# A change to a kernel

A Trainium2 kernel in Tile for eight cores. Each change is traced through the code before it is run; then its result is given, and at the end why.

## The inputs

From the reference program:

~~~python
kernel_name = 'mk_adj_resnorm_d1_adj_r2_68ea5c'
_drawn_inputs = setup_float32
def setup_float32(seed: int=0):
    np.random.seed(seed)
    _w = jnp.asarray
    def _rec_inputs():
        import jax
        import jax.numpy as jnp
        _gk = jax.random.key(0)
        x = -0.0005207 + 1.001 * jax.random.normal(jax.random.fold_in(_gk, 1), (4096, 128), jnp.float32)
        _a = jax.random.bernoulli(jax.random.fold_in(_gk, 2), 0.000976562, (4096, 4096))
        _a = jnp.logical_or(_a, jnp.eye(4096, dtype=bool))
        _af = _a.astype(jnp.float32)
        adj = _af
        return (x, adj)
    x, adj = _rec_inputs()
    def _L0_gnn_setup():
        import jax, jax.numpy as jnp
        import numpy as np
        N = 4096
        D_IN = 128
        D_OUT = 128
        key = jax.random.key(0)
        k_x, k_a, k_w, k_bias = jax.random.split(key, 4)
        x = jax.random.normal(k_x, (N, D_IN), dtype=jnp.float32)
        A_shape = jax.random.randint(k_a, (N, N), 0, 2).astype(jnp.float32)
        A_shape = A_shape.at[jnp.arange(N), jnp.arange(N)].set(1.0)
        lim = 1.0 / np.sqrt(D_IN)
        W = jax.random.uniform(k_w, (D_OUT, D_IN), jnp.float32, -lim, lim)
        bias = jax.random.uniform(k_bias, (D_OUT,), jnp.float32, -lim, lim)
        b = jnp.ones((1,), dtype=jnp.float32)
        return {'x': x, 'A_shape': A_shape, 'W': W, 'bias': bias, 'b': b}
    _L0_gnn_all = _L0_gnn_setup()
    _L0_gnn_in = {k: v for k, v in _L0_gnn_all.items() if k in ('W', 'bias', 'b')}
    del _L0_gnn_all
    return {'x': x, 'adj': adj, 'L0_gnn_W': _L0_gnn_in['W'], 'L0_gnn_bias': _L0_gnn_in['bias'], 'L0_gnn_b': _L0_gnn_in['b']}
def setup_float32(seed=0):
    import zlib
    import numpy as np
    out = dict(_drawn_inputs(seed))
    spreads = {}
    factors = {}
    for name, (base, spread) in spreads.items():
        noise = np.random.default_rng([zlib.crc32(name.encode()), seed]).standard_normal(out[name].shape)
        drawn = base * np.exp(spread * noise) if base else spread * noise
        out[name] = jnp.asarray(drawn.astype(out[name].dtype))
    for name, factor in factors.items():
        out[name] = (out[name] * factor).astype(out[name].dtype)
    return out
def setup_inputs():
    return {k: jnp.asarray(v).astype(jnp.bfloat16) for k, v in setup_float32(0).items()}
~~~

## The kernel

This version passes the check below.

~~~python
from concourse import bass, mybir
import concourse.masks as masks
from concourse.libnrt import PhysicalAddress, get_dma_mask_from_physical, logical_to_physical_core_id
F32 = mybir.dt.float32
I32 = mybir.dt.int32
BF = mybir.dt.bfloat16
ACT = mybir.ActivationFunctionType
ALU = mybir.AluOpType
AX = mybir.AxisListType
N, D, P, B = 4096, 128, 128, 512
DW = D + 2
POOL, SP = mybir.EngineType.Pool, mybir.EngineType.SP
def input_shard_spec():
    return {}
def _route(arm, rank):
    base = arm.logical - arm.logical % 8
    pa = PhysicalAddress.from_phys(logical_to_physical_core_id(base + rank, arm.node_id_4), node_id=arm.node_id_4)
    return pa
def _mask(src, dst):
    return get_dma_mask_from_physical(src.phys, dst.phys)
ORDER = """
S0 at0 th0 xt2 at1 xe2 ex0 S1 th1 e2_0 e1_0 ex1 et0 S2 es0 at2 th2 e2_1 oj0 e1_1 xt3 ex2 S3 oc0 xe3 et1 th3 e1_2
av0 e2_2 at3 ex3 S4 es1 at4 th4 e2_3 et2 e1_3 oj1 ex4 es2 S5 oc1 X1 av1 th5 e1_4 et3 e2_4 oj2 ex5 es3 S6 oc2 at5 th6
et4 e1_5 xt4 ex6 S7 es4 oj3 xe4 th7 e2_6 at6 oc3 X2 av2 ex7 e1_6 S8 et6 th8 oj4 es6 av4 ex8 oc4 S9 av3 th9 at7 oj6
ex9 e1_7 av5 oc6 X3 W1 ra1 at8 at9 e1_8 av6 W2 ra2 e1_9 av7 av8 W3 ra3 av9
""".split()
STEPS = [(1, 0), (1, 1), (2, 0), (2, 1), (3, 0), (0, 0), (3, 1), (0, 1), (4, 0), (4, 1)]
LAST = {1: 1, 2: 3, 3: 6}
def kernel(tc, ins, outs):
    nc = tc.nc
    x, adj, W, bias, b = ins["x"], ins["adj"], ins["L0_gnn_W"], ins["L0_gnn_bias"], ins["L0_gnn_b"]
    out = outs[0]
    pid = nc.sync.partition_id()
    off = [nc.sync.snap(((pid + k) % 8) * B) for k in range(5)]
    with (
        tc.sbuf_pool(name="const", bufs=1) as cp,
        tc.sbuf_pool(name="work", bufs=4) as wp,
        tc.psum_pool(name="ps_s", bufs=1) as ps_s,
        tc.psum_pool(name="ps_a", bufs=2) as ps_a,
        tc.psum_pool(name="ps_e", bufs=1) as ps_e,
        tc.psum_pool(name="ps_o", bufs=1) as ps_o,
        tc.manual_schedule(engines={mybir.EngineType.PE, mybir.EngineType.Activation, mybir.EngineType.DVE,
                                    mybir.EngineType.Pool, mybir.EngineType.SP}),
    ):
        bb = cp.tile([P, 1], BF, name="bb")
        wt = cp.tile([P, D], BF, name="wt")
        bias_r = cp.tile([1, D], BF, name="bias_r")
        ones_r = cp.tile([1, P], BF, name="ones_r")
        xN = cp.tile([P, 4, DW], BF, name="xN")
        xI = cp.tile([P, 4, D], BF, name="xI")
        xq = {k: cp.tile([P, 4, D], BF, name=f"xq{k}") for k in (1, 2)}
        x1 = {k: cp.tile([P, 4, DW], BF, name=f"x1_{k}") for k in (1, 2, 3, 4)}
        x1[0] = xN
        aIJ = {k: cp.tile([P, 4, B], BF, name=f"aij{k}") for k in range(5)}
        aJI = {k: cp.tile([P, 4, B], BF, name=f"aji{k}") for k in (1, 2, 3)}
        eps = cp.tile([P, 1], F32, name="eps")
        warm = cp.tile([P, B], BF, name="warm")
        idf = cp.tile([P, P], F32, name="idf")
        idb = cp.tile([P, P], BF, name="idb")
        bs = cp.tile([P, 1], F32, name="bs")
        def rows(k):
            return x[bass.ds(off[k], B), :].rearrange("(p t) d -> p t d", t=4)
        def load_ij(k):
            nc.sync.dma_start(
                out=aIJ[k][:],
                in_=adj[bass.ds(off[0], B), bass.ds(off[k], B)].rearrange("(t p) j -> p t j", p=P))
        def load_ji(k):
            nc.sync.dma_start(
                out=aJI[k][:],
                in_=adj[bass.ds(off[k], B), bass.ds(off[0], B)].rearrange("(p t) j -> p t j", t=4))
        nc.scalar.preload_act_table(ACT.Sqrt)
        nc.scalar.dma_start(out=bb[:], in_=b[:].partition_broadcast(P))
        nc.gpsimd.memset(warm[:], 0.0)
        nc.gpsimd.memset(xN[:, :, D:DW], 1.0)
        for k in (1, 2, 3, 4):
            nc.gpsimd.memset(x1[k][:, :, D:DW], 1.0)
        nc.gpsimd.memset(eps[:], 1e-5)
        nc.gpsimd.memset(ones_r[:], 1.0)
        nc.sync.dma_start(out=xN[:, :, 0:D], in_=x[bass.ds(off[0], B), :].rearrange("(t p) d -> p t d", p=P))
        nc.sync.dma_start(out=xq[1][:], in_=rows(1))
        nc.sync.dma_start(out=xq[2][:], in_=rows(2))
        load_ij(1)
        load_ji(1)
        nc.sync.dma_start(out=x1[1][:, :, 0:D], in_=rows(1))
        nc.sync.dma_start(out=x1[3][:, :, 0:D], in_=rows(3))
        load_ij(2)
        load_ji(2)
        nc.sync.dma_start(out=x1[2][:, :, 0:D], in_=rows(2))
        nc.sync.dma_start(out=x1[4][:, :, 0:D], in_=rows(4))
        load_ij(3)
        load_ji(3)
        load_ij(0)
        load_ij(4)
        nc.sync.dma_start(out=xI[:], in_=rows(0))
        nc.sync.dma_start(out=wt[:], in_=W[:, :])
        nc.sync.dma_start(out=bias_r[:], in_=bias[:].rearrange("(o d) -> o d", o=1))
        masks.make_identity(nc, idf[:])
        wps = ps_e.tile([P, B], F32, name="oj")
        for _ in range(9):
            nc.tensor.matmul(out=wps[:], lhsT=warm[:, 0:P], rhs=warm[:], start=True, stop=True)
        nc.vector.tensor_copy(out=idb[:], in_=idf[:])
        nc.vector.tensor_scalar(out=bs[:], in0=bb[:], scalar1=0.125, scalar2=None, op0=ALU.mult)
        ss = cp.tile([P, 12], F32, name="ss")
        nrm = cp.tile([P, 12], F32, name="nrm")
        rn = cp.tile([P, 12], F32, name="rn")
        junk = cp.tile([P, D], BF, name="junk")
        junk2 = cp.tile([P, D], BF, name="junk2")
        xnN = cp.tile([P, 4, D], BF, name="xnN")
        xnq = {k: cp.tile([P, 4, D], BF, name=f"xnq{k}") for k in (2, 3, 4)}
        xnT = {k: cp.tile([P, 4, P], BF, name=f"xnT{k}") for k in range(5)}
        ownT = cp.tile([P, 4, P], BF, name="ownT")
        def sq(src, c, eng):
            for t in ((0, 1) if eng == "a" else (2, 3)):
                if eng == "a":
                    nc.scalar.activation(out=junk[:], in_=src[:, t, 0:D], func=ACT.Square,
                                         accum_out=ss[:, c + t:c + t + 1])
                else:
                    nc.vector.scalar_tensor_tensor(out=junk2[:], in0=src[:, t, 0:D], scalar=1.0, in1=src[:, t, 0:D],
                                                   op0=ALU.mult, op1=ALU.mult, accum_out=ss[:, c + t:c + t + 1])
        sq(xN, 0, "a")
        sq(xN, 0, "v")
        nc.scalar.activation(out=nrm[:, 0:4], in_=ss[:, 0:4], func=ACT.Sqrt)
        sq(xq[1], 4, "a")
        sq(xq[1], 4, "v")
        pt1 = ps_a.tile([P, 4, P], BF, name="at")
        for t in range(4):
            nc.tensor.transpose(out=pt1[:, t], in_=xq[1][:, t], identity=idb[:])
        sq(xq[2], 8, "a")
        nc.vector.reciprocal(out=rn[:, 0:4], in_=nrm[:, 0:4])
        pt0 = ps_a.tile([P, 4, P], BF, name="at")
        for t in range(4):
            nc.vector.tensor_scalar(out=xnN[:, t], in0=xN[:, t, 0:D], scalar1=rn[:, t:t + 1], scalar2=None,
                                    op0=ALU.mult)
            nc.tensor.transpose(out=pt0[:, t], in_=xnN[:, t], identity=idb[:])
        nc.vector.tensor_scalar(out=ownT[:], in0=pt0[:], scalar1=bs[:, 0:1], scalar2=None, op0=ALU.mult)
        sq(xq[2], 8, "v")
        nc.scalar.activation(out=nrm[:, 4:12], in_=ss[:, 4:12], func=ACT.Sqrt)
        nc.scalar.preload_act_table_set("exp_and_others")
        nc.vector.tensor_copy(out=xnT[1][:], in_=pt1[:])
        nc.vector.reciprocal(out=rn[:, 4:12], in_=nrm[:, 4:12])
        nc.vector.tensor_copy(out=xnT[0][:], in_=pt0[:])
        for t in range(4):
            nc.vector.tensor_scalar(out=xnq[2][:, t], in0=xq[2][:, t], scalar1=rn[:, 8 + t:9 + t], scalar2=None,
                                    op0=ALU.mult)
        def prep(k):
            s2 = wp.tile([P, 4, D], F32, name="sq")
            sk = cp.tile([P, 4], F32, name=f"sk{k}")
            rk = cp.tile([P, 4], F32, name=f"rk{k}")
            t1 = cp.tile([P, 4], F32, name=f"t1{k}")
            xs = x1[k][:, :, 0:D]
            nc.gpsimd.tensor_tensor(out=s2[:], in0=xs, in1=xs, op=ALU.mult)
            w = D
            while w > 1:
                w //= 2
                o = s2[:, :, 0:w] if w > 1 else sk[:].unsqueeze(2)
                nc.gpsimd.tensor_tensor(out=o, in0=s2[:, :, 0:w], in1=s2[:, :, w:2 * w], op=ALU.add)
            nc.gpsimd.tensor_scalar(out=rk[:].bitcast(I32), in0=sk[:].bitcast(I32), scalar1=-0.5,
                                    scalar2=float(0x5F3759DF), op0=ALU.mult, op1=ALU.add)
            for _ in range(3):
                nc.gpsimd.tensor_tensor(out=t1[:], in0=rk[:], in1=rk[:], op=ALU.mult)
                nc.gpsimd.tensor_tensor(out=t1[:], in0=t1[:], in1=sk[:], op=ALU.mult)
                nc.gpsimd.tensor_scalar(out=t1[:], in0=t1[:], scalar1=-0.5, scalar2=1.5, op0=ALU.mult, op1=ALU.add)
                nc.gpsimd.tensor_tensor(out=rk[:], in0=rk[:], in1=t1[:], op=ALU.mult)
            nc.gpsimd.tensor_tensor(out=xnq[k][:], in0=xs, in1=rk[:].unsqueeze(2).to_broadcast([P, 4, D]),
                                    op=ALU.mult)
        prep(3)
        prep(4)
        acc = [ps_o.tile([P, 2, DW], F32, name=f"acc{a}") for a in range(2)]
        send = {k: cp.tile([P, 4, DW], BF, name=f"send{k}") for k in (1, 2, 3)}
        recv = {k: cp.tile([P, 4, DW], BF, name=f"recv{k}") for k in (1, 2, 3)}
        first = [True, True]
        def accumulate(it, lhsT, rhs):
            a = it // 2
            nc.tensor.matmul(out=acc[a][:, it % 2], lhsT=lhsT, rhs=rhs, start=first[a], stop=True,
                             skip_group_check=True)
            first[a] = False
        T = {}
        def op_S(n):
            k, half = STEPS[n]
            T["s", n] = s = ps_s.tile([P, 2, B], F32, name="s")
            for h in range(2):
                nc.tensor.matmul(out=s[:, h], lhsT=xnT[k][:, 2 * half + h],
                                 rhs=ownT[:].rearrange("p t q -> p (t q)"), start=True, stop=True)
        def op_th(n):
            k, half = STEPS[n]
            s = T.pop(("s", n))
            T["tt", n] = tt = wp.tile([P, 2, B], F32, name="tt")
            if k == 1:
                for h in range(2):
                    c = 4 + 2 * half + h
                    nc.scalar.activation(out=tt[:, h], in_=s[:, h], func=ACT.Tanh, scale=rn[:, c:c + 1])
            else:
                nc.scalar.activation(out=tt[:], in_=s[:], func=ACT.Tanh)
        def op_ex(n):
            tt = T.pop(("tt", n))
            T["g", n] = g = wp.tile([P, 2, B], BF, name="g")
            nc.scalar.activation(out=g[:], in_=tt[:], func=ACT.Exp, scale=8.0)
        def op_at(n):
            k, half = STEPS[n]
            T["at", n] = at = ps_a.tile([P, 2, 4, P], BF, name="at")
            for h in range(2):
                jt = 2 * half + h
                for it in range(4):
                    src = aIJ[k][:, it, jt * P:(jt + 1) * P] if k == 0 else \
                        aIJ[k][:, it].rearrange("p (q t) -> p t q", t=4)[:, jt]
                    nc.tensor.transpose(out=at[:, h, it], in_=src, identity=idb[:])
        def op_e1_(n):
            at = T.pop(("at", n))
            T["e1", n] = e1 = wp.tile([P, 2, B], BF, name="e1")
            nc.vector.tensor_tensor(out=e1[:], in0=T["g", n][:], in1=at[:].rearrange("p h t q -> p h (t q)"),
                                    op=ALU.mult)
        def op_av(n):
            k, half = STEPS[n]
            e1 = T.pop(("e1", n))
            for pr in range(2):
                for h in range(2):
                    ev = e1[:, h].rearrange("p (q t) -> p t q", t=4)
                    for it in (2 * pr, 2 * pr + 1):
                        accumulate(it, ev[:, it], x1[k][:, 2 * half + h])
        def op_e2_(n):
            k, half = STEPS[n]
            T["e2", n] = e2 = wp.tile([P, 2, B], BF, name="e2")
            nc.vector.tensor_tensor(out=e2[:], in0=T["g", n][:], in1=aJI[k][:, 2 * half:2 * half + 2], op=ALU.mult)
        def op_et(n):
            e2 = T.pop(("e2", n))
            T["et", n] = et = ps_e.tile([P, 2, 4, P], BF, name="et")
            for h in range(2):
                for it in range(4):
                    nc.tensor.transpose(out=et[:, h, it], in_=e2[:, h, it * P:(it + 1) * P], identity=idb[:])
        def op_es(n):
            et = T.pop(("et", n))
            T["ets", n] = ets = wp.tile([P, 2, 4, P], BF, name="ets")
            nc.vector.tensor_copy(out=ets[:].rearrange("p h t q -> p (h t q)").bitcast(F32),
                                  in_=et[:].rearrange("p h t q -> p (h t q)").bitcast(F32))
        def op_oj(n):
            ets = T.pop(("ets", n))
            T["oj", n] = oj = ps_e.tile([P, 2, DW], F32, name="oj")
            for h in range(2):
                for it in range(4):
                    nc.tensor.matmul(out=oj[:, h], lhsT=ets[:, h, it], rhs=xN[:, it],
                                     start=(h == 0 and it == 0), stop=True, skip_group_check=True)
        def op_oc(n):
            k, half = STEPS[n]
            nc.vector.tensor_copy(out=send[k][:, 2 * half:2 * half + 2], in_=T.pop(("oj", n))[:])
        def op_xt(k):
            T["xt", k] = pt = ps_a.tile([P, 4, P], BF, name="at")
            for q in range(4):
                nc.tensor.transpose(out=pt[:, q], in_=xnq[k][:, q], identity=idb[:])
        def op_xe(k):
            nc.vector.tensor_copy(out=xnT[k][:], in_=T.pop(("xt", k))[:])
        every = cp.tile([P, 2, 8, 2 * D], BF, name="every")
        mine = cp.tile([P, 2, 2 * D], BF, name="mine")
        outv = out.rearrange("(r p t) d -> p r (t d)", r=8, t=4)
        cc_cm = tc.collective(replica_groups=[list(range(8))],
                              shared_outs=[recv[1][:], recv[2][:], recv[3][:], every[:, 0], every[:, 1]], sems=5)
        with cc_cm as cc:
            def op_X(k):
                for arm in tc.SwitchCoreId([POOL], n=128):
                    dst = _route(arm, (arm.logical % 8 + k) % 8)
                    cc.remote_dma(recv[k][:], send[k][:], remote_sem=cc.sems[k - 1], pid=dst.pnc,
                                  routing_id=dst.rid, dma_engine_mask=_mask(arm.pa, dst))
            def op_W(k):
                for arm in tc.SwitchCoreId([POOL], n=128):
                    src = _route(arm, (arm.logical % 8 - k) % 8)
                    cc.wait_inc(cc.sems[k - 1], _mask(src, arm.pa).bit_count(), acquire=[recv[k][:]])
            def op_ra(k):
                for it in range(4):
                    accumulate(it, idb[:], recv[k][:, it])
            fns = dict(S=op_S, th=op_th, ex=op_ex, at=op_at, e1_=op_e1_, av=op_av, e2_=op_e2_, et=op_et, es=op_es,
                       oj=op_oj, oc=op_oc, xt=op_xt, xe=op_xe, X=op_X, W=op_W, ra=op_ra)
            for tok in ORDER:
                cut = -1
                fns[tok[:cut]](int(tok[cut:]))
            nc.scalar.preload_act_table(ACT.Sqrt)
            wp_ = ps_a.tile([P, P], BF, name="at")
            nc.tensor.transpose(out=wp_[:], in_=wt[:], identity=idb[:])
            wT = cp.tile([P, D], BF, name="wT")
            nc.scalar.copy(out=wT[:], in_=wp_[:])
            y = ps_s.tile([P, 2, B], F32, name="s")
            rs = cp.tile([P, 2, 2], F32, name="rs")
            st = cp.tile([P, 4, 6], F32, name="st")
            mv = cp.tile([P, 4, 2], F32, name="mv")
            sd = cp.tile([P, 2, 2], F32, name="sd")
            rstd = cp.tile([P, 2, 2], F32, name="rstd")
            for a in range(2):
                for q in range(2):
                    nc.tensor.matmul(out=y[:, a, q * D:(q + 1) * D], lhsT=idb[:], rhs=xI[:, 2 * a + q],
                                     start=(q == 0), stop=True, skip_group_check=True)
                    nc.tensor.matmul(out=y[:, a, q * D:(q + 1) * D], lhsT=ones_r[:], rhs=bias_r[:],
                                     start=False, stop=True, skip_group_check=True)
            us, ups = [], []
            for a in range(2):
                nc.vector.reciprocal(out=rs[:, a], in_=acc[a][:, :, D])
                u = wp.tile([P, 2, D], BF, name="u")
                nc.vector.tensor_tensor(out=u[:], in0=acc[a][:, :, 0:D],
                                        in1=rs[:, a].unsqueeze(2).to_broadcast([P, 2, D]), op=ALU.mult)
                up = ps_a.tile([P, 2, P], BF, name="at")
                for q in range(2):
                    nc.tensor.transpose(out=up[:, q], in_=u[:, q], identity=idb[:])
                uT = wp.tile([P, 2, P], BF, name="uT")
                nc.scalar.copy(out=uT[:], in_=up[:])
                for q in range(2):
                    nc.tensor.matmul(out=y[:, a, q * D:(q + 1) * D], lhsT=uT[:, q], rhs=wT[:], start=False,
                                     stop=True, skip_group_check=True)
            for a in range(2):
                for q in range(2):
                    t = 2 * a + q
                    nc.vector.bn_stats(out=st[:, t], in_=y[:, a, q * D:(q + 1) * D])
                    nc.vector.bn_aggr(out=mv[:, t], in_=st[:, t])
                nc.scalar.activation(out=sd[:, a], in_=mv[:, 2 * a:2 * a + 2, 1], func=ACT.Sqrt, bias=eps[:])
                nc.vector.reciprocal(out=rstd[:, a], in_=sd[:, a])
                for q in range(2):
                    t = 2 * a + q
                    nc.vector.tensor_scalar(out=mine[:, a, q * D:(q + 1) * D], in0=y[:, a, q * D:(q + 1) * D],
                                            scalar1=mv[:, t, 0:1], scalar2=rstd[:, a, q:q + 1],
                                            op0=ALU.subtract, op1=ALU.mult)
                for arm in tc.SwitchCoreId([POOL, SP], n=128):
                    rk = arm.logical % 8
                    if rk:
                        dst = _route(arm, 0)
                        cc.remote_dma(every[:, a, rk], mine[:, a], remote_sem=cc.sems[3 + a],
                                      pid=dst.pnc, routing_id=dst.rid, dma_engine_mask=_mask(arm.pa, dst))
                    else:
                        tot = sum(_mask(_route(arm, s), arm.pa).bit_count() for s in range(1, 8))
                        cc.wait_inc(cc.sems[3 + a], tot, acquire=[every[:, a]])
                        c0 = slice(a * 2 * D, (a + 1) * 2 * D)
                        nc.sync.dma_start(out=outv[:, 0, c0], in_=mine[:, a])
                        nc.sync.dma_start(out=outv[:, 1:8, c0], in_=every[:, a, 1:8])
~~~

## The check

Each version is built for the chip and then run in the instruction-level simulator with its race detector on. The run must end, and the outputs must be finite and agree with the reference within bounds. A version can fail by a data race, a semaphore race, a deadlock, NaN or inf, wrong values, a read of memory that it has not written, or a refusal by the build. The simulator fills memory that was never written with NaN and refuses most reads of bytes that still belong to an earlier tile. Tile gives a tile its slot at its first write; tiles of one tag take their slots in the order in which the code first writes them, while other ready work may be reordered; a deadlock over slots is found when the kernel is built.

## Change 1, to the kernel above

~~~diff
--- before.py
+++ after.py
@@ -19,13 +19,12 @@
 def _mask(src, dst):
     return get_dma_mask_from_physical(src.phys, dst.phys)
 ORDER = """
-S0 at0 th0 xt2 at1 xe2 ex0 S1 th1 e2_0 e1_0 ex1 et0 S2 es0 at2 th2 e2_1 oj0 e1_1 xt3 ex2 S3 oc0 xe3 et1 th3 e1_2
-av0 e2_2 at3 ex3 S4 es1 at4 th4 e2_3 et2 e1_3 oj1 ex4 es2 S5 oc1 X1 av1 th5 e1_4 et3 e2_4 oj2 ex5 es3 S6 oc2 at5 th6
-et4 e1_5 xt4 ex6 S7 es4 oj3 xe4 th7 e2_6 at6 oc3 X2 av2 ex7 e1_6 S8 et6 th8 oj4 es6 av4 ex8 oc4 S9 av3 th9 at7 oj6
-ex9 e1_7 av5 oc6 X3 W1 ra1 at8 at9 e1_8 av6 W2 ra2 e1_9 av7 av8 W3 ra3 av9
+S0 at0 at1 th0 ex0 S1 th1 e1_0 e2_0 xt2 ex1 av0 xe2 et0 e1_1 S2 at3 es0 th2 at2 e2_1 oj0 ex2 S3 oc0 et1 e1_2 th3 av1
+es1 xt3 ex3 S4 e2_2 oj1 xe3 th4 e1_3 et2 oc1 av2 ex4 es2 X1 S5 e2_3 at4 th5 oj2 e1_4 et3 ex5 oc2 S6 es3 at5 th6 e2_5
+oj3 e1_5 xt4 ex6 et5 oc3 xe4 W1 ra1 X2 av5 es5 S7 e2_6 oj5 th7 et6 oc5 av4 ex7 es6 S8 oj6 th8 at7 oc6 at6 ex8 X3
+e1_7 S9 e1_6 av3 th9 at8 av6 ex9 e1_8 W2 ra2 av7 at9 yp0 e1_9 W3 ra3 av8 av9
 """.split()
-STEPS = [(1, 0), (1, 1), (2, 0), (2, 1), (3, 0), (0, 0), (3, 1), (0, 1), (4, 0), (4, 1)]
-LAST = {1: 1, 2: 3, 3: 6}
+STEPS = [(1, 0), (1, 1), (2, 0), (2, 1), (0, 0), (3, 0), (3, 1), (4, 0), (0, 1), (4, 1)]
 def kernel(tc, ins, outs):
     nc = tc.nc
     x, adj, W, bias, b = ins["x"], ins["adj"], ins["L0_gnn_W"], ins["L0_gnn_bias"], ins["L0_gnn_b"]
@@ -48,7 +47,7 @@
         ones_r = cp.tile([1, P], BF, name="ones_r")
         xN = cp.tile([P, 4, DW], BF, name="xN")
         xI = cp.tile([P, 4, D], BF, name="xI")
-        xq = {k: cp.tile([P, 4, D], BF, name=f"xq{k}") for k in (1, 2)}
+        xq = {k: cp.tile([P, 4, D], BF, name=f"xq{k}") for k in (1, 2, 3, 4)}
         x1 = {k: cp.tile([P, 4, DW], BF, name=f"x1_{k}") for k in (1, 2, 3, 4)}
         x1[0] = xN
         aIJ = {k: cp.tile([P, 4, B], BF, name=f"aij{k}") for k in range(5)}
@@ -76,95 +75,99 @@
             nc.gpsimd.memset(x1[k][:, :, D:DW], 1.0)
         nc.gpsimd.memset(eps[:], 1e-5)
         nc.gpsimd.memset(ones_r[:], 1.0)
-        nc.sync.dma_start(out=xN[:, :, 0:D], in_=x[bass.ds(off[0], B), :].rearrange("(t p) d -> p t d", p=P))
+        def load_x1(k):
+            nc.sync.dma_start(out=x1[k][:, :, 0:D], in_=rows(k))
+        nc.sync.dma_start(out=xI[:], in_=rows(0))
         nc.sync.dma_start(out=xq[1][:], in_=rows(1))
         nc.sync.dma_start(out=xq[2][:], in_=rows(2))
         load_ij(1)
+        nc.sync.dma_start(out=xq[3][:], in_=rows(3))
+        nc.sync.dma_start(out=xq[4][:], in_=rows(4))
         load_ji(1)
-        nc.sync.dma_start(out=x1[1][:, :, 0:D], in_=rows(1))
-        nc.sync.dma_start(out=x1[3][:, :, 0:D], in_=rows(3))
+        load_x1(1)
         load_ij(2)
+        nc.sync.dma_start(out=xN[:, :, 0:D], in_=x[bass.ds(off[0], B), :].rearrange("(t p) d -> p t d", p=P))
         load_ji(2)
-        nc.sync.dma_start(out=x1[2][:, :, 0:D], in_=rows(2))
-        nc.sync.dma_start(out=x1[4][:, :, 0:D], in_=rows(4))
+        load_x1(2)
         load_ij(3)
         load_ji(3)
+        load_x1(3)
+        load_ij(4)
         load_ij(0)
-        load_ij(4)
-        nc.sync.dma_start(out=xI[:], in_=rows(0))
+        load_x1(4)
         nc.sync.dma_start(out=wt[:], in_=W[:, :])
         nc.sync.dma_start(out=bias_r[:], in_=bias[:].rearrange("(o d) -> o d", o=1))
         masks.make_identity(nc, idf[:])
-        wps = ps_e.tile([P, B], F32, name="oj")
-        for _ in range(9):
-            nc.tensor.matmul(out=wps[:], lhsT=warm[:, 0:P], rhs=warm[:], start=True, stop=True)
+        def warm_up(n):
+            wps = ps_e.tile([P, B], F32, name="oj")
+            for _ in range(n):
+                nc.tensor.matmul(out=wps[:], lhsT=warm[:, 0:P], rhs=warm[:], start=True, stop=True)
+        warm_up(8)
         nc.vector.tensor_copy(out=idb[:], in_=idf[:])
         nc.vector.tensor_scalar(out=bs[:], in0=bb[:], scalar1=0.125, scalar2=None, op0=ALU.mult)
-        ss = cp.tile([P, 12], F32, name="ss")
+        ss = cp.tile([P, 20], F32, name="ss")
         nrm = cp.tile([P, 12], F32, name="nrm")
-        rn = cp.tile([P, 12], F32, name="rn")
+        rn = cp.tile([P, 20], F32, name="rn")
+        nt = cp.tile([P, 8], F32, name="nt")
         junk = cp.tile([P, D], BF, name="junk")
-        junk2 = cp.tile([P, D], BF, name="junk2")
-        xnN = cp.tile([P, 4, D], BF, name="xnN")
+        junk2 = cp.tile([P, 12, D], BF, name="junk2")
+        xnI = cp.tile([P, 4, D], BF, name="xnI")
         xnq = {k: cp.tile([P, 4, D], BF, name=f"xnq{k}") for k in (2, 3, 4)}
-        xnT = {k: cp.tile([P, 4, P], BF, name=f"xnT{k}") for k in range(5)}
-        ownT = cp.tile([P, 4, P], BF, name="ownT")
-        def sq(src, c, eng):
-            for t in ((0, 1) if eng == "a" else (2, 3)):
-                if eng == "a":
-                    nc.scalar.activation(out=junk[:], in_=src[:, t, 0:D], func=ACT.Square,
-                                         accum_out=ss[:, c + t:c + t + 1])
-                else:
-                    nc.vector.scalar_tensor_tensor(out=junk2[:], in0=src[:, t, 0:D], scalar=1.0, in1=src[:, t, 0:D],
-                                                   op0=ALU.mult, op1=ALU.mult, accum_out=ss[:, c + t:c + t + 1])
-        sq(xN, 0, "a")
-        sq(xN, 0, "v")
+        xnT = {k: cp.tile([P, 5, P], BF, name=f"xnT{k}") for k in range(5)}
+        ownT = cp.tile([P, B], BF, name="ownT")
+        wT = xnT[4][:, 4]
+        def sq_act(src, c, t):
+            nc.scalar.activation(out=junk[:], in_=src[:, t], func=ACT.Square, accum_out=ss[:, c + t:c + t + 1])
+        def sq_dve(src, c, t):
+            nc.vector.scalar_tensor_tensor(out=junk2[:, (c + t) % 12], in0=src[:, t], scalar=1.0, in1=src[:, t],
+                                           op0=ALU.mult, op1=ALU.mult, accum_out=ss[:, c + t:c + t + 1])
+        def normalise(k, eng):
+            for t in range(4):
+                c = 4 * k + t
+                eng.tensor_scalar(out=xnq[k][:, t], in0=xq[k][:, t], scalar1=rn[:, c:c + 1], scalar2=None,
+                                  op0=ALU.mult)
+        for t in (0, 1):
+            sq_act(xI, 0, t)
+            sq_dve(xI, 0, 2 + t)
         nc.scalar.activation(out=nrm[:, 0:4], in_=ss[:, 0:4], func=ACT.Sqrt)
-        sq(xq[1], 4, "a")
-        sq(xq[1], 4, "v")
+        for t in (0, 1):
+            sq_act(xq[1], 4, t)
+            sq_dve(xq[1], 4, 2 + t)
         pt1 = ps_a.tile([P, 4, P], BF, name="at")
         for t in range(4):
             nc.tensor.transpose(out=pt1[:, t], in_=xq[1][:, t], identity=idb[:])
-        sq(xq[2], 8, "a")
+        warm_up(1)
+        for t in range(4):
+            sq_act(xq[2], 8, t)
         nc.vector.reciprocal(out=rn[:, 0:4], in_=nrm[:, 0:4])
         pt0 = ps_a.tile([P, 4, P], BF, name="at")
         for t in range(4):
-            nc.vector.tensor_scalar(out=xnN[:, t], in0=xN[:, t, 0:D], scalar1=rn[:, t:t + 1], scalar2=None,
-                                    op0=ALU.mult)
-            nc.tensor.transpose(out=pt0[:, t], in_=xnN[:, t], identity=idb[:])
-        nc.vector.tensor_scalar(out=ownT[:], in0=pt0[:], scalar1=bs[:, 0:1], scalar2=None, op0=ALU.mult)
-        sq(xq[2], 8, "v")
+            nc.vector.tensor_scalar(out=xnI[:, t], in0=xI[:, t], scalar1=rn[:, t:t + 1], scalar2=None, op0=ALU.mult)
+            nc.tensor.transpose(out=pt0[:, t], in_=xnI[:, t], identity=idb[:])
+        nc.vector.tensor_copy(out=xnT[1][:, 0:4], in_=pt1[:])
+        nc.vector.tensor_scalar(out=ownT[:].rearrange("p (q t) -> p t q", t=4), in0=pt0[:], scalar1=bs[:, 0:1],
+                                scalar2=None, op0=ALU.mult)
+        warm_up(2)
         nc.scalar.activation(out=nrm[:, 4:12], in_=ss[:, 4:12], func=ACT.Sqrt)
         nc.scalar.preload_act_table_set("exp_and_others")
-        nc.vector.tensor_copy(out=xnT[1][:], in_=pt1[:])
         nc.vector.reciprocal(out=rn[:, 4:12], in_=nrm[:, 4:12])
-        nc.vector.tensor_copy(out=xnT[0][:], in_=pt0[:])
-        for t in range(4):
-            nc.vector.tensor_scalar(out=xnq[2][:, t], in0=xq[2][:, t], scalar1=rn[:, 8 + t:9 + t], scalar2=None,
-                                    op0=ALU.mult)
-        def prep(k):
-            s2 = wp.tile([P, 4, D], F32, name="sq")
-            sk = cp.tile([P, 4], F32, name=f"sk{k}")
-            rk = cp.tile([P, 4], F32, name=f"rk{k}")
-            t1 = cp.tile([P, 4], F32, name=f"t1{k}")
-            xs = x1[k][:, :, 0:D]
-            nc.gpsimd.tensor_tensor(out=s2[:], in0=xs, in1=xs, op=ALU.mult)
-            w = D
-            while w > 1:
-                w //= 2
-                o = s2[:, :, 0:w] if w > 1 else sk[:].unsqueeze(2)
-                nc.gpsimd.tensor_tensor(out=o, in0=s2[:, :, 0:w], in1=s2[:, :, w:2 * w], op=ALU.add)
-            nc.gpsimd.tensor_scalar(out=rk[:].bitcast(I32), in0=sk[:].bitcast(I32), scalar1=-0.5,
-                                    scalar2=float(0x5F3759DF), op0=ALU.mult, op1=ALU.add)
-            for _ in range(3):
-                nc.gpsimd.tensor_tensor(out=t1[:], in0=rk[:], in1=rk[:], op=ALU.mult)
-                nc.gpsimd.tensor_tensor(out=t1[:], in0=t1[:], in1=sk[:], op=ALU.mult)
-                nc.gpsimd.tensor_scalar(out=t1[:], in0=t1[:], scalar1=-0.5, scalar2=1.5, op0=ALU.mult, op1=ALU.add)
-                nc.gpsimd.tensor_tensor(out=rk[:], in0=rk[:], in1=t1[:], op=ALU.mult)
-            nc.gpsimd.tensor_tensor(out=xnq[k][:], in0=xs, in1=rk[:].unsqueeze(2).to_broadcast([P, 4, D]),
-                                    op=ALU.mult)
-        prep(3)
-        prep(4)
+        normalise(2, nc.vector)
+        for k in (3, 4):
+            for t in range(4):
+                sq_dve(xq[k], 4 * k, t)
+        nc.vector.tensor_copy(out=xnT[0][:, 0:4].rearrange("p a j -> p (a j)").rearrange("p (q t) -> p t q", t=4),
+                              in_=pt0[:])
+        rs_, sv = rn[:, 12:20], ss[:, 12:20]
+        nc.gpsimd.tensor_scalar(out=rs_.bitcast(I32), in0=sv.bitcast(I32), scalar1=-0.5, scalar2=float(0x5F3759DF),
+                                op0=ALU.mult, op1=ALU.add)
+        for _ in range(3):
+            nc.gpsimd.tensor_tensor(out=nt[:], in0=rs_, in1=rs_, op=ALU.mult)
+            nc.gpsimd.tensor_tensor(out=nt[:], in0=nt[:], in1=sv, op=ALU.mult)
+            nc.gpsimd.tensor_scalar(out=nt[:], in0=nt[:], scalar1=-0.5, scalar2=1.5, op0=ALU.mult, op1=ALU.add)
+            nc.gpsimd.tensor_tensor(out=rs_, in0=rs_, in1=nt[:], op=ALU.mult)
+        for k in (3, 4):
+            nc.gpsimd.tensor_tensor(out=xnq[k][:], in0=xq[k][:],
+                                    in1=rn[:, 4 * k:4 * k + 4].unsqueeze(2).to_broadcast([P, 4, D]), op=ALU.mult)
         acc = [ps_o.tile([P, 2, DW], F32, name=f"acc{a}") for a in range(2)]
         send = {k: cp.tile([P, 4, DW], BF, name=f"send{k}") for k in (1, 2, 3)}
         recv = {k: cp.tile([P, 4, DW], BF, name=f"recv{k}") for k in (1, 2, 3)}
@@ -180,7 +183,7 @@
             T["s", n] = s = ps_s.tile([P, 2, B], F32, name="s")
             for h in range(2):
                 nc.tensor.matmul(out=s[:, h], lhsT=xnT[k][:, 2 * half + h],
-                                 rhs=ownT[:].rearrange("p t q -> p (t q)"), start=True, stop=True)
+                                 rhs=ownT[:], start=True, stop=True)
         def op_th(n):
             k, half = STEPS[n]
             s = T.pop(("s", n))
@@ -243,11 +246,23 @@
             k, half = STEPS[n]
             nc.vector.tensor_copy(out=send[k][:, 2 * half:2 * half + 2], in_=T.pop(("oj", n))[:])
         def op_xt(k):
-            T["xt", k] = pt = ps_a.tile([P, 4, P], BF, name="at")
+            T["xt", k] = pt = ps_a.tile([P, 5, P], BF, name="at")
             for q in range(4):
                 nc.tensor.transpose(out=pt[:, q], in_=xnq[k][:, q], identity=idb[:])
+            if k == 4:
+                nc.tensor.transpose(out=pt[:, 4], in_=wt[:], identity=idb[:])
         def op_xe(k):
-            nc.vector.tensor_copy(out=xnT[k][:], in_=T.pop(("xt", k))[:])
+            n = 5 if k == 4 else 4
+            nc.vector.tensor_copy(out=xnT[k][:, 0:n], in_=T.pop(("xt", k))[:, 0:n])
+        y = []
+        def op_yp(_):
+            for a in range(2):
+                y.append(ps_e.tile([P, 2, D], F32, name=("et", "oj")[a]))
+                for q in range(2):
+                    nc.tensor.matmul(out=y[a][:, q], lhsT=idb[:], rhs=xI[:, 2 * a + q],
+                                     start=(q == 0), stop=True, skip_group_check=True)
+                    nc.tensor.matmul(out=y[a][:, q], lhsT=ones_r[:], rhs=bias_r[:],
+                                     start=False, stop=True, skip_group_check=True)
         every = cp.tile([P, 2, 8, 2 * D], BF, name="every")
         mine = cp.tile([P, 2, 2 * D], BF, name="mine")
         outv = out.rearrange("(r p t) d -> p r (t d)", r=8, t=4)
@@ -267,53 +282,41 @@
                 for it in range(4):
                     accumulate(it, idb[:], recv[k][:, it])
             fns = dict(S=op_S, th=op_th, ex=op_ex, at=op_at, e1_=op_e1_, av=op_av, e2_=op_e2_, et=op_et, es=op_es,
-                       oj=op_oj, oc=op_oc, xt=op_xt, xe=op_xe, X=op_X, W=op_W, ra=op_ra)
+                       oj=op_oj, oc=op_oc, xt=op_xt, xe=op_xe, X=op_X, W=op_W, ra=op_ra,
+                       yp=op_yp)
             for tok in ORDER:
                 cut = -1
                 fns[tok[:cut]](int(tok[cut:]))
             nc.scalar.preload_act_table(ACT.Sqrt)
-            wp_ = ps_a.tile([P, P], BF, name="at")
-            nc.tensor.transpose(out=wp_[:], in_=wt[:], identity=idb[:])
-            wT = cp.tile([P, D], BF, name="wT")
-            nc.scalar.copy(out=wT[:], in_=wp_[:])
-            y = ps_s.tile([P, 2, B], F32, name="s")
             rs = cp.tile([P, 2, 2], F32, name="rs")
             st = cp.tile([P, 4, 6], F32, name="st")
             mv = cp.tile([P, 4, 2], F32, name="mv")
             sd = cp.tile([P, 2, 2], F32, name="sd")
             rstd = cp.tile([P, 2, 2], F32, name="rstd")
-            for a in range(2):
-                for q in range(2):
-                    nc.tensor.matmul(out=y[:, a, q * D:(q + 1) * D], lhsT=idb[:], rhs=xI[:, 2 * a + q],
-                                     start=(q == 0), stop=True, skip_group_check=True)
-                    nc.tensor.matmul(out=y[:, a, q * D:(q + 1) * D], lhsT=ones_r[:], rhs=bias_r[:],
-                                     start=False, stop=True, skip_group_check=True)
-            us, ups = [], []
+            nb = cp.tile([P, 2, 1], F32, name="nb")
+            u = [wp.tile([P, 2, D], BF, name="u") for _ in range(2)]
+            uT = [wp.tile([P, 2, P], BF, name="uT") for _ in range(2)]
             for a in range(2):
                 nc.vector.reciprocal(out=rs[:, a], in_=acc[a][:, :, D])
-                u = wp.tile([P, 2, D], BF, name="u")
-                nc.vector.tensor_tensor(out=u[:], in0=acc[a][:, :, 0:D],
-                                        in1=rs[:, a].unsqueeze(2).to_broadcast([P, 2, D]), op=ALU.mult)
+            nc.vector.tensor_tensor(out=u[0][:], in0=acc[0][:, :, 0:D],
+                                    in1=rs[:, 0].unsqueeze(2).to_broadcast([P, 2, D]), op=ALU.mult)
+            for q in range(2):
+                nc.scalar.activation(out=u[1][:, q], in_=acc[1][:, q, 0:D], func=ACT.Copy, scale=rs[:, 1, q:q + 1])
+            for a in range(2):
                 up = ps_a.tile([P, 2, P], BF, name="at")
                 for q in range(2):
-                    nc.tensor.transpose(out=up[:, q], in_=u[:, q], identity=idb[:])
-                uT = wp.tile([P, 2, P], BF, name="uT")
-                nc.scalar.copy(out=uT[:], in_=up[:])
-                for q in range(2):
-                    nc.tensor.matmul(out=y[:, a, q * D:(q + 1) * D], lhsT=uT[:, q], rhs=wT[:], start=False,
+                    nc.tensor.transpose(out=up[:, q], in_=u[a][:, q], identity=idb[:])
+                nc.vector.tensor_copy(out=uT[a][:], in_=up[:])
+                for q in range(2):
+                    nc.tensor.matmul(out=y[a][:, q], lhsT=uT[a][:, q], rhs=wT, start=False,
                                      stop=True, skip_group_check=True)
             for a in range(2):
                 for q in range(2):
-                    t = 2 * a + q
-                    nc.vector.bn_stats(out=st[:, t], in_=y[:, a, q * D:(q + 1) * D])
-                    nc.vector.bn_aggr(out=mv[:, t], in_=st[:, t])
+                    nc.vector.bn_stats(out=st[:, 2 * a + q], in_=y[a][:, q])
+                for q in range(2):
+                    nc.vector.bn_aggr(out=mv[:, 2 * a + q], in_=st[:, 2 * a + q])
                 nc.scalar.activation(out=sd[:, a], in_=mv[:, 2 * a:2 * a + 2, 1], func=ACT.Sqrt, bias=eps[:])
-                nc.vector.reciprocal(out=rstd[:, a], in_=sd[:, a])
-                for q in range(2):
-                    t = 2 * a + q
-                    nc.vector.tensor_scalar(out=mine[:, a, q * D:(q + 1) * D], in0=y[:, a, q * D:(q + 1) * D],
-                                            scalar1=mv[:, t, 0:1], scalar2=rstd[:, a, q:q + 1],
-                                            op0=ALU.subtract, op1=ALU.mult)
+            def ship(a):
                 for arm in tc.SwitchCoreId([POOL, SP], n=128):
                     rk = arm.logical % 8
                     if rk:
@@ -326,3 +329,12 @@
                         c0 = slice(a * 2 * D, (a + 1) * 2 * D)
                         nc.sync.dma_start(out=outv[:, 0, c0], in_=mine[:, a])
                         nc.sync.dma_start(out=outv[:, 1:8, c0], in_=every[:, a, 1:8])
+            for a in range(2):
+                nc.vector.reciprocal(out=rstd[:, a], in_=sd[:, a])
+                nc.vector.scalar_tensor_tensor(out=nb[:, a], in0=mv[:, 2 * a + 1, 0:1], scalar=-1.0,
+                                               in1=rstd[:, a, 1:2], op0=ALU.mult, op1=ALU.mult)
+                nc.vector.tensor_scalar(out=mine[:, a, 0:D], in0=y[a][:, 0], scalar1=mv[:, 2 * a, 0:1],
+                                        scalar2=rstd[:, a, 0:1], op0=ALU.subtract, op1=ALU.mult)
+                nc.scalar.activation(out=mine[:, a, D:2 * D], in_=y[a][:, 1], func=ACT.Identity,
+                                     bias=nb[:, a], scale=rstd[:, a, 1:2])
+                ship(a)
~~~

### Trace

1. The diff in order.
- ORDER and STEPS: new token order; steps 4 to 8 permuted; `LAST` dropped. Touches tags s, at, et, oj, tt, g, e1, e2, ets.
- Loads: `xq` gains 3 and 4; `xI` is loaded first, `xN` later; `load_x1` helper.
- `warm_up(8)`, `(1)`, `(2)`: three tiles of tag `oj`.
- Norms: `ss` and `rn` 20 wide, `nt`, `junk2` 12 slices, `xnI`, `xnT` with 5 slices, `ownT` flat, `wT` inside `xnT[4]`; `prep` replaced by a Pool Newton loop on `rn[:, 12:20]`.
- `op_xt`/`op_xe`: fifth slice for k == 4.
- `op_yp`: `y[0]` in tag `et`, `y[1]` in tag `oj`.
- Tail: `u[1]` on ScalarE; `nb`; `mine` halves from VectorE and ScalarE; `ship(a)`.

2. Are the tokens complete? S, th, ex, at, e1_, av each carry 0..9 once (at3 before at2, at7 before at6, e1_7 before e1_6, av5 av4 av3 in that order). STEPS puts k in {1,2,3} at n = 0,1,2,3,5,6. e2_, et, es, oj, oc carry exactly those six, so `aJI[0]` and `send[4]` are never indexed. `yp0` cuts to `yp`, which is in `fns`. `LAST` has no remaining reader in the printed code.

3. Do sends follow their data? `send[1]` is filled by oc0, oc1, then X1. `send[2]` by oc2, oc3, then X2; `send[3]` by oc5, oc6, then X3. W1 now precedes X2 on Pool: W1 waits for the neighbour's X1, which sits before any W on every core, so no ring of waits forms. ra1 stalls PE, but X1 on every core needs only work before it. Each of sems 0..2 has one waiter and its own count.

4. Slots of tag `at` (2). pt1, pt0 are read by the copies into `xnT[1]`, `ownT`, `xnT[0]` before at0 and at1 need them. First trip: at0, at1 live; e1_0 frees one, xt2 takes it. xe2 frees xt2 for at3; e1_1 frees at1 for at2. Middle: at xt3, at3 is still live (e1_3 comes later), while e1_2 has freed at2. Could a strict rotation give xt3 the slot of at3? That would be a cycle, since xe3 precedes e1_3 on VectorE; but the allocator takes a slot from the free pool, and at2's is free. Then at4 after xe3 and e1_3, at5, xt4 after e1_4 and e1_5, at7 and at6 after xe4. Last: at8 and at9 after e1_7, e1_6; the two `up` tiles after e1_9.

5. The other tags. `s` has one slot: S(n+1) follows th(n) every time, S9 after th8 included. `et`: es(n) precedes the next et through es6; `oj`: oc precedes the next oj through oc6. yp0 stands after both. `g`, 4 slots: at ex8, g6, g7, g8 are live; ex9 follows e1_7 and e1_6. `e1`: at e1_6 the live set is 3, 7, 6. Every consumer also follows its producer in the text: oj5 after es5, S5 after xe3, S7 after xe4. The text is an order in which all can run, hence no slot cycle.

6. Layout of own rows. `xI` has row 4p+t at [p, t]. So `pt0[d,t,q]` is row 4q+t, and `ownT[:].rearrange("p (q t) -> p t q", t=4)` stores it at column 4q+t: natural order, as `at` flattened `(t q)` gives and as `aJI` columns hold. `xnT[0][:, 0:4]` merges to 512 contiguous elements and gets the same treatment, so `xnT[0][:, jt]` is natural block jt, matching the k == 0 branch of `op_at` and natural `xN` as `x1[0]`. Values agree.

7. Who writes the norms? c = 4k+t: `xI` fills 0..3, `xq[1]` 4..7, `xq[2]` 8..11 (all ScalarE), `sq_dve` 12..19. Sqrt and reciprocal cover 0:4 and 4:12; Pool covers 12:20 from `ss[:, 12:20]`. `op_th` for k == 1 reads 4..7. `rs_` and `sv` are fp32 views bitcast to I32 as wide as each other, 8 columns, with `nt` also 8. Pool touches SBUF only. `xnq[3]` and `xnq[4]` use rn 12:16 and 16:20, both written earlier. Cross-engine and same-engine waits are generated from tile overlaps. `junk2` index (c+t)%12 stays in 0..7.

8. `wT`: xt4 transposes `wt` into `pt[:, 4]`, bytes 1024..1279 of one bank, and xe4 copies 0:5. For k = 2, 3 only 0:4 is copied, so the unwritten fifth slice is not read. `rhs=wT` comes after xe4, holding [in, out]; `uT[a][:, q]` is [in, rows]. The product is right.

9. PSUM: s 2 banks, at 2, et and oj 1 each, acc 2: eight. Is the `y[a]` accumulation sound? The Trainium skill's PSUM page says a starting matmul clears bits over the whole bank. q = 0 starts and bias adds; q = 1 finds clear bits, overwrites, and bias adds; no later start touches that bank before the `uT` matmuls add. Each `y[a]` has its own bank, 1024 bytes.

Warm tiles in `oj` are only overwritten by PE itself, then by oj0.

10. SBUF: `xq` adds 2 KiB, `junk2` 2.75, `xnT` 1.25; removal of four 2 KiB `sq` slots outweighs that.

11. Tail, operands. `func=ACT.Copy, scale=rs[:, 1, q:q+1]` is a [P,1] fp32 pointer, which ACTIVATE takes as scale; bias is untouched. It reads bank acc1 after the reciprocal that made `rs[:, 1]`, while VectorE reads acc0. `nb[:, a]` is [P,1] = −mean·rstd, so Identity gives y·rstd − mean·rstd, equal to the subtract-multiply form. `bn_aggr` precedes both.

12. Can VectorE's `tensor_scalar` on `y[a][:, 0]` and ScalarE's `Identity` on `y[a][:, 1]` meet in one bank? After `nb` nothing in the data orders them, and the PSUM page says read against read collides. Both are accesses of one tile, however, and Tile's bank tracking serializes any same-bank pair of two engines within a tensor, so a wait is placed. `bn_stats` of `y[0]` against PE on `y[1]` concerns different banks.

13. `ship(a)`: `mine[:, a]` has both halves written before the remote copy or the local store is issued in program order, and tile dependencies cover both engines. Writing `mine[:, 1]` touches bytes disjoint from those sent for a = 0. sems 3 and 4 each keep one wait.

14. Weighing. No fault was followed to a failure. The riskiest new access is the ScalarE read of `y[a][:, 1]` beside VectorE's read of `y[a][:, 0]`, closed by same-tile bank serialization; next is xt3's slot, closed by e1_2 standing before it. The forecast is a pass, with residual risk in a bank conflict.

Verdict before the run: it passes the check (chance of passing: 86 in 100).

### Result

The version passed the check.

## Why change 1 passed

A near version deadlocked:

~~~text
concourse.bass_interp.DeadlockException: Deadlock detected!
Tile at_307 (needed by I-308, InstMatmult from kernel.py::251) is waiting for a slot of tag 'at' (without tag= or offset=, a tile's tag is its name) of pool 'ps_a' (bufs=2); all of that tag's slots are held by at_286, at_295.
If the tiles on a line above must be live at the same time, raise bufs= for their tag or give some of them another tag.
Core 0, ins I-309, InstMatmult from kernel.py::251 deadlocked waiting for instruction I-308, InstMatmult from kernel.py::251 to start in instruction I-309
[cut]
~~~

From that version to this one:

~~~diff
--- before.py
+++ after.py
@@ -20,10 +20,10 @@
     return get_dma_mask_from_physical(src.phys, dst.phys)
 ORDER = """
-S0 at0 at1 th0 xt2 ex0 S1 xe2 th1 e2_0 e1_0 et0 ex1 S2 es0 av0 th2 e1_1 oj0 e2_1 at2 ex2 oc0 S3 et1 e2_2 th3 av1 es1
-xt3 ex3 xt4 e1_2 et2 xe3 oj1 e2_3 S4 es2 av2 th4 oc1 et3 xe4 X1 oj2 ex4 es3 S5 oc2 at4 e2_4 th5 oj3 e1_4 et4 ex5 oc3
-S6 es4 X2 av4 th6 e2_5 oj4 W1 ra1 ex6 oc4 et5 S7 es5 at3 th7 oj5 e1_3 W2 ra2 ex7 S8 oc5 av3 X3 th8 at5 at6 ex8 e1_5
-S9 e1_6 av5 th9 at7 av6 ex9 e1_7 W3 ra3 at8 av7 e1_8 at9 av8 e1_9 yp0 av9
+S0 at0 at1 th0 ex0 S1 th1 e1_0 e2_0 xt2 ex1 av0 xe2 et0 e1_1 S2 at3 es0 th2 at2 e2_1 oj0 ex2 S3 oc0 et1 e1_2 th3 av1
+es1 xt3 ex3 S4 e2_2 oj1 xe3 th4 e1_3 et2 oc1 av2 ex4 es2 X1 S5 e2_3 at4 th5 oj2 e1_4 et3 ex5 oc2 S6 es3 at5 th6 e2_5
+oj3 e1_5 xt4 ex6 et5 oc3 xe4 W1 ra1 X2 av5 es5 S7 e2_6 oj5 th7 et6 oc5 av4 ex7 es6 S8 oj6 th8 at7 oc6 at6 ex8 X3
+e1_7 S9 e1_6 av3 th9 at8 av6 ex9 e1_8 W2 ra2 av7 at9 yp0 e1_9 W3 ra3 av8 av9
 """.split()
-STEPS = [(1, 0), (1, 1), (2, 0), (2, 1), (3, 0), (3, 1), (4, 0), (4, 1), (0, 0), (0, 1)]
+STEPS = [(1, 0), (1, 1), (2, 0), (2, 1), (0, 0), (3, 0), (3, 1), (4, 0), (0, 1), (4, 1)]
 def kernel(tc, ins, outs):
     nc = tc.nc
~~~

The easiest place to break is tag `at` of `ps_a`, which has two slots shared by `op_at` and `op_xt`. `tc.manual_schedule` fixes each engine's order to the text.

In the near version the order is `S0 at0 at1 th0 xt2 ex0 S1 xe2 th1 e2_0 e1_0`. `at0` and `at1` fill both slots. `xt2` needs one, the first of which is freed by `e1_0`. On VectorE, `e1_0` stands behind `xe2`, which reads what `xt2` writes. That is a ring.

The message says at_307 waits and at_286 and at_295 hold the slots. Line 251 is the transpose of `xnq[k]` in `op_xt`, by the line numbers of the diff of change 1; the last diff replaces lines one for one and does not shift it. The numbers then give `at0`, `at1` and `xt2`: eight transposes fit between 286 and 295, and at_295, eight more and `th0` (one tile, two activations) lead to 307.

This version has `th1 e1_0 e2_0 xt2 ex1 av0 xe2`. `e1_0` precedes `xe2` on VectorE and needs only S0, `th0`, `ex0` and `at0`, so a slot comes free. The same holds later: `e1_2` precedes `xt3`, and `e1_4` and `e1_5` precede `xt4`. The two-slot limit comes from `ps_a`, `bufs=2`, and from the message. Tile found the near deadlock in building, so nothing of it reaches a chip.

The trace in hindsight. Steps 4 and 5 decided it: each allocation of tag `at` follows, in the text, the release it needs. Step 3 is too wide in "W1 waits for the neighbour's X1": `cc.wait_inc` as called only declares a count and by itself holds no engine. The later read of `recv[1]`, in `ra1` on PE, waits for that count. The conclusion that no ring forms stands, since `X1` stands before `ra1` and needs nothing from it. What covers the open doubt of step 14, the bank shared by `y[a][:, 0]` and `y[a][:, 1]`, is Tile's same-bank serialization, on which step 12 rested. No step rested on left-out lines.

To carry over. When a hand-written order over a two-slot tag is rearranged, check for each new tile that the read freeing its slot does not stand, on its own engine, behind a reader of that new tile.
